# Feed-forward residual moved from accumulated identity matmuls in the ffn2 bank to PE transposes, with an SBUF copy and a Pool bias add

A Trainium2 kernel in raw Bass, reviewed for correctness before it was run.

## The reference

~~~python
import numpy as np
import jax
import jax.numpy as jnp
def _softmax(x, axis=-1):
    return jax.nn.softmax(x, axis=axis)
def _gelu(x):
    return jax.nn.gelu(x, approximate=True)
def _silu(x):
    return jax.nn.silu(x)
def _sigmoid(x):
    return jax.nn.sigmoid(x)
def _layernorm(x, axis=-1, eps=1e-05):
    m = jnp.mean(x, axis=axis, keepdims=True)
    v = jnp.var(x, axis=axis, keepdims=True)
    return (x - m) / jnp.sqrt(v + eps)
def _scatter_add(tgt, idx, src, axis=0):
    return tgt.at[idx].add(src)
def _segment_sum(src, seg, n):
    return jax.ops.segment_sum(src, seg, n)
kernel_name = 'mk_adj_resnorm_d2_adj_r2_8d173a'
def setup_inputs(seed: int=0):
    np.random.seed(seed)
    _w = jnp.asarray
    def _rec_inputs():
        import jax
        import jax.numpy as jnp
        _gk = jax.random.key(seed)
        x = 7.22e-05 + 1 * jax.random.normal(jax.random.fold_in(_gk, 1), (64, 128, 256), jnp.float32)
        _a = jax.random.bernoulli(jax.random.fold_in(_gk, 2), 0.125, (128, 128))
        _a = jnp.logical_or(_a, jnp.swapaxes(_a, -1, -2))
        _a = jnp.logical_or(_a, jnp.eye(128, dtype=bool))
        adj = _a.astype(jnp.int32)
        return (x, adj)
    x, adj = _rec_inputs()
    def _L0_gnn_setup():
        import jax, jax.numpy as jnp
        import numpy as np
        LEAKY_ALPHA = 0.01
        NEG_INF = -1000000000.0
        LN_EPS = 1e-05
        def _gat_heads(x, adj, W, a):
            O = W.shape[-1]
            Wh = jnp.einsum('bnf,hfo->bhno', x, W)
            f1 = jnp.einsum('bhno,ho->bhn', Wh, a[:, :O])
            f2 = jnp.einsum('bhno,ho->bhn', Wh, a[:, O:])
            e = f1[:, :, :, None] + f2[:, :, None, :]
            e = jnp.where(e > 0, e, LEAKY_ALPHA * e)
            e = jnp.where(adj[None, None] > 0, e, NEG_INF)
            attn = jax.nn.softmax(e, axis=-1)
            return jnp.einsum('bhnm,bhmo->bhno', attn, Wh)
        key = jax.random.key(seed)
        ks = jax.random.split(key, 10)
        B, N, F_in, F_hid, H, F_out, D_ff = (8, 1024, 256, 256, 4, 256, 256)
        s = 0.05
        return {'enc_inputs': jax.random.normal(ks[0], (B, N, F_in), jnp.float32), 'adj': jax.random.randint(ks[1], (N, N), 0, 2, jnp.int32), 'W_heads': jax.random.normal(ks[2], (H, F_in, F_hid), jnp.float32) * s, 'a_heads': jax.random.normal(ks[3], (H, 2 * F_hid), jnp.float32) * s, 'W_out': jax.random.normal(ks[4], (H * F_hid, F_out), jnp.float32) * s, 'a_out': jax.random.normal(ks[5], (2 * F_out,), jnp.float32) * s, 'w1': jax.random.normal(ks[6], (F_out, D_ff), jnp.float32) * s, 'b1': jnp.zeros((D_ff,), jnp.float32), 'w2': jax.random.normal(ks[7], (D_ff, F_out), jnp.float32) * s, 'b2': jnp.zeros((F_out,), jnp.float32), 'ln_gamma': jnp.ones((F_out,), jnp.float32), 'ln_beta': jnp.zeros((F_out,), jnp.float32)}
    _L0_gnn_all = _L0_gnn_setup()
    _L0_gnn_in = {k: v for k, v in _L0_gnn_all.items() if k in ('W_heads', 'a_heads', 'W_out', 'a_out', 'w1', 'b1', 'w2', 'b2', 'ln_gamma', 'ln_beta')}
    del _L0_gnn_all
    def _L1_gnn_setup():
        import jax, jax.numpy as jnp
        import numpy as np
        D_MODEL = 256
        NUM_HEADS = 8
        D_HEAD = D_MODEL // NUM_HEADS
        B, N = (4, 1024)
        key = jax.random.key(seed)
        ks = jax.random.split(key, 10)
        s = 1.0 / np.sqrt(D_MODEL)
        inp = {'h': jax.random.normal(ks[0], (B, N, D_MODEL), dtype=jnp.float32), 'adj': jax.random.randint(ks[1], (N, N), 0, 2, dtype=jnp.int32), 'Wq': jax.random.uniform(ks[2], (D_MODEL, D_MODEL), jnp.float32, -s, s), 'bq': jax.random.uniform(ks[3], (D_MODEL,), jnp.float32, -s, s), 'Wk': jax.random.uniform(ks[4], (D_MODEL, D_MODEL), jnp.float32, -s, s), 'bk': jax.random.uniform(ks[5], (D_MODEL,), jnp.float32, -s, s), 'Wv': jax.random.uniform(ks[6], (D_MODEL, D_MODEL), jnp.float32, -s, s), 'bv': jax.random.uniform(ks[7], (D_MODEL,), jnp.float32, -s, s), 'Wo': jax.random.uniform(ks[8], (D_MODEL, D_MODEL), jnp.float32, -s, s), 'bo': jax.random.uniform(ks[9], (D_MODEL,), jnp.float32, -s, s)}
        return inp
    _L1_gnn_all = _L1_gnn_setup()
    _L1_gnn_in = {k: v for k, v in _L1_gnn_all.items() if k in ('Wq', 'bq', 'Wk', 'bk', 'Wv', 'bv', 'Wo', 'bo')}
    del _L1_gnn_all
    return {'x': x, 'adj': adj, 'L0_gnn_W_heads': _L0_gnn_in['W_heads'], 'L0_gnn_a_heads': _L0_gnn_in['a_heads'], 'L0_gnn_W_out': _L0_gnn_in['W_out'], 'L0_gnn_a_out': _L0_gnn_in['a_out'], 'L0_gnn_w1': _L0_gnn_in['w1'], 'L0_gnn_b1': _L0_gnn_in['b1'], 'L0_gnn_w2': _L0_gnn_in['w2'], 'L0_gnn_b2': _L0_gnn_in['b2'], 'L0_gnn_ln_gamma': _L0_gnn_in['ln_gamma'], 'L0_gnn_ln_beta': _L0_gnn_in['ln_beta'], 'L1_gnn_Wq': _L1_gnn_in['Wq'], 'L1_gnn_bq': _L1_gnn_in['bq'], 'L1_gnn_Wk': _L1_gnn_in['Wk'], 'L1_gnn_bk': _L1_gnn_in['bk'], 'L1_gnn_Wv': _L1_gnn_in['Wv'], 'L1_gnn_bv': _L1_gnn_in['bv'], 'L1_gnn_Wo': _L1_gnn_in['Wo'], 'L1_gnn_bo': _L1_gnn_in['bo']}
def reference(x, adj, L0_gnn_W_heads, L0_gnn_a_heads, L0_gnn_W_out, L0_gnn_a_out, L0_gnn_w1, L0_gnn_b1, L0_gnn_w2, L0_gnn_b2, L0_gnn_ln_gamma, L0_gnn_ln_beta, L1_gnn_Wq, L1_gnn_bq, L1_gnn_Wk, L1_gnn_bk, L1_gnn_Wv, L1_gnn_bv, L1_gnn_Wo, L1_gnn_bo):
    import jax
    import jax.numpy as jnp
    def _L0_gnn_ref(enc_inputs, adj, W_heads, a_heads, W_out, a_out, w1, b1, w2, b2, ln_gamma, ln_beta):
        import jax, jax.numpy as jnp
        import numpy as np
        LEAKY_ALPHA = 0.01
        NEG_INF = -1000000000.0
        LN_EPS = 1e-05
        def _gat_heads(x, adj, W, a):
            O = W.shape[-1]
            Wh = jnp.einsum('bnf,hfo->bhno', x, W)
            f1 = jnp.einsum('bhno,ho->bhn', Wh, a[:, :O])
            f2 = jnp.einsum('bhno,ho->bhn', Wh, a[:, O:])
            e = f1[:, :, :, None] + f2[:, :, None, :]
            e = jnp.where(e > 0, e, LEAKY_ALPHA * e)
            e = jnp.where(adj[None, None] > 0, e, NEG_INF)
            attn = jax.nn.softmax(e, axis=-1)
            return jnp.einsum('bhnm,bhmo->bhno', attn, Wh)
        B, N, _ = enc_inputs.shape
        h = jax.nn.elu(_gat_heads(enc_inputs, adj, W_heads, a_heads))
        h = jnp.transpose(h, (0, 2, 1, 3)).reshape(B, N, -1)
        out = _gat_heads(h, adj, W_out[None], a_out[None])[:, 0]
        out = jax.nn.elu(out)
        ffn = jnp.maximum(out @ w1 + b1, 0.0) @ w2 + b2
        y = ffn + out
        mu = jnp.mean(y, axis=-1, keepdims=True)
        var = jnp.var(y, axis=-1, keepdims=True)
        return (y - mu) / jnp.sqrt(var + LN_EPS) * ln_gamma + ln_beta
    def _L1_gnn_ref(h, adj, Wq, bq, Wk, bk, Wv, bv, Wo, bo):
        import jax, jax.numpy as jnp
        import numpy as np
        D_MODEL = 256
        NUM_HEADS = 8
        D_HEAD = D_MODEL // NUM_HEADS
        B, N = (4, 1024)
        b, n, _ = h.shape
        def split_heads(x):
            return x.reshape(b, n, NUM_HEADS, D_HEAD).transpose(0, 2, 1, 3)
        q = split_heads(h @ Wq.T + bq)
        k = split_heads(h @ Wk.T + bk)
        v = split_heads(h @ Wv.T + bv)
        scale = 1.0 / np.sqrt(D_HEAD)
        scores = jnp.einsum('bhqd,bhkd->bhqk', q, k) * scale
        mask = (adj == 0)[None, None, :, :]
        scores = jnp.where(mask, -jnp.inf, scores)
        attn = jax.nn.softmax(scores, axis=-1)
        out = jnp.einsum('bhqk,bhkd->bhqd', attn, v)
        out = out.transpose(0, 2, 1, 3).reshape(b, n, D_MODEL)
        return out @ Wo.T + bo
    x = _layernorm(x + _L0_gnn_ref(x, adj, L0_gnn_W_heads, L0_gnn_a_heads, L0_gnn_W_out, L0_gnn_a_out, L0_gnn_w1, L0_gnn_b1, L0_gnn_w2, L0_gnn_b2, L0_gnn_ln_gamma, L0_gnn_ln_beta), axis=-1)
    x = _layernorm(x + _L1_gnn_ref(x, adj, L1_gnn_Wq, L1_gnn_bq, L1_gnn_Wk, L1_gnn_bk, L1_gnn_Wv, L1_gnn_bv, L1_gnn_Wo, L1_gnn_bo), axis=-1)
    return x
_drawn_inputs = setup_inputs
def setup_inputs(seed=0):
    import zlib
    import numpy as np
    out = dict(_drawn_inputs(seed))
    spreads = {'L0_gnn_b1': (0.0, 0.1),
     'L0_gnn_b2': (0.0, 0.1),
     'L0_gnn_ln_gamma': (1.0, 0.2),
     'L0_gnn_ln_beta': (0.0, 0.1)}
    factors = {'L1_gnn_Wq': 5.308,
     'L1_gnn_bq': 8.0,
     'L1_gnn_Wk': 5.319,
     'L1_gnn_bk': 8.0,
     'L1_gnn_bv': 2.913}
    for name, (base, spread) in spreads.items():
        noise = np.random.default_rng([zlib.crc32(name.encode()), seed]).standard_normal(out[name].shape)
        drawn = base * np.exp(spread * noise) if base else spread * noise
        out[name] = jnp.asarray(drawn.astype(out[name].dtype))
    for name, factor in factors.items():
        out[name] = (out[name] * factor).astype(out[name].dtype)
    return out
~~~

## The kernel before

This version passed the check below.

Parts that the change does not touch are left out, as marked.

~~~python
from contextlib import ExitStack
import concourse.bass as bass
from concourse import mybir
F32 = mybir.dt.float32
F32R = mybir.dt.float32r
BF16 = mybir.dt.bfloat16
I32 = mybir.dt.int32
ALU = mybir.AluOpType
ACT = mybir.ActivationFunctionType
AX = mybir.AxisListType.X
P = 128
F = 256
KC = F // P
G = 2
HA = 4
O1 = HA * F
K1 = O1 // P
HM = 8
DH = F // HM
RT = P // DH
OB = HM // RT
MASKED = -1e11
SLOPE = 0.01
EPS = 1e-5
LAGS = {"X": 0, "A": 1, "B": 2, "D": 3, "C": 4, "E": 5}
LOW = 32
PRODUCTS = [
    ("add_scores_0", "b5", "A", "leaky_0"), ("add_scores_1", "b6", "A", "leaky_1"),
    ("proj", "b7", "E", "y2_ready"), ("qk_scores_0", "d0", "C", "qk_sub_0"), ("qk_scores_1", "d1", "C", "qk_sub_1"),
    ("ffn1", "b4", "D", "hid_high"), ("wh2_0", "b5", "B", "wh2_ready_0"), ("v", "b6", "C", "v_ready"),
    ("ffn2", "b4", "D", "y_ready"), ("wh2_1", "b7", "B", "wh2_ready_1"), ("wh_0", "d0", "A", "wh_ready_0"),
    ("wh_1", "d1", "A", "wh_ready_1"), ("p_t_0", "b5", "A", "p_t_ready_0"), ("p_t_1", "b6", "A", "p_t_ready_1"),
    ("qk_probs_t_0", "d0", "C", "qk_pt_ready_0"), ("f2_t", "b4", "B", "f2_t_ready"), ("gat_0", "d1", "A", "gat_ready_0"),
    ("x1_t", "b7", "D", "x1_t_low"), ("add2_scores", "b4", "B", "leaky2"), ("qk_probs_t_1", "d0", "C", "qk_pt_ready_1"),
    ("f_t", "b5", "X", "f_t_low"), ("q", "b7", "D", "q_ready"), ("mha_t", "b6", "C", "mha_t_low"),
    ("gat_1", "d0", "A", "gat_ready_1"), ("p2_t", "b4", "B", "p2_t_ready"), ("k", "b5", "D", "k_ready"),
    ("gat2", "b4", "B", "gat2_ready"),
]
PLACE = {product: place for product, place, _, _ in PRODUCTS}
class Count:
    def __init__(self, base, step=0, turn=None):
        self.base, self.step, self.turn = base, step, turn
    def first(self, n):
        return self.turn is None and self.base == n
    def plus(self, n):
# ... lines 46 to 52 left out
def build(nc, x, xT, adj, W_heads, W_headsT, a_heads, W_out, W_outT, a_out, w1, b1, w2, b2, ln_gamma, ln_beta,
          WqT, bq, WkT, bk, WvT, bv, WoT, bo, eye, pick, pick2, out):
    NB = x.shape[0]
    NG = NB // G
    FULL = LAGS["E"] + 3
    TURNS = (NG - FULL) // 2
# ... lines 59 to 61 left out
    with ExitStack() as ctx:
        def sb(name, shape, dt=F32):
            return ctx.enter_context(nc.sbuf_tensor(name, shape, dt))
# ... lines 65 to 67 left out
        wf_w = parts("wf_w", [P, KC, P])
        wo_w = parts("wo_w", [P, K1, F + 2])
        w1_w = parts("w1_w", [P, KC, F])
        w2_w = parts("w2_w", [P, KC, F])
        wq_w = parts("wq_w", [P, KC, F])
        wk_w = parts("wk_w", [P, KC, F])
        wv_w = parts("wv_w", [P, KC, F])
        wp_w = parts("wp_w", [P, KC, F])
        ident = sb("ident", [P, P])
        ident_r = sb("ident_r", [P, P], F32R)
        ident_b = sb("ident_b", [P, P], BF16)
        mask4 = sb("mask4", [P, 4, P], BF16)
        pick_r = sb("pick_r", [LOW + 2 * HA, 2 * HA, P], F32R)
        pick2_f = sb("pick2_f", [4, 2, P])
        pick2_r = sb("pick2_r", [4, 2, P], F32R)
        ones_r = sb("ones_r", [P, P], F32R)
        colsum = sb("colsum", [P, F + 2])
        gamma_r = sb("gamma_r", [P, F])
        beta_r = sb("beta_r", [P, F])
# ... lines 87 to 110 left out
        add2_max = sb("add2_max", [P, G])
        add2_sum = sb("add2_sum", [P, G])
        add2_rec = sb("add2_rec", [P, G])
        add2_pt = sb("add2_pt", [P, G, P])
        shared = sb("shared", [P, K1 * (F + 2)])
        gat2_e = shared[:, 0:512].rearrange("p (k b n) -> p k b n", k=KC, b=G)
        gat2_g = shared[:, 512:1024].rearrange("p (k b n) -> p k b n", k=KC, b=G)
        y2 = shared[:, 1024:2048].rearrange("p (a b n) -> p a b n", a=2, b=G)
        gat2_gp = parts("gat2_gp", [P, KC, G, P])
        hid = sb("hid", [P, KC, G, P])
        hid_p = parts("hid_p", [P, KC, G, P])
        y = sb("y", [P, G, F])
        stats = sb("stats", [P, G, 6])
        mv = sb("mv", [P, G, 2])
        vare = sb("vare", [P, G])
        rstd = sb("rstd", [P, G])
        x_res = sb("x_res", [P, 2, G, F])
        xb = sb("xb", [P, G, F])
        stats1 = sb("stats1", [P, G, 6])
# ... lines 130 to 170 left out
        bank = {"d0": ctx.enter_context(nc.psum_tensor("d0", [P, 1024], F32)),
                "d1": ctx.enter_context(nc.psum_tensor("d1", [P, 1024], F32))}
        for name in ("b4", "b5", "b6", "b7"):
            bank[name] = ctx.enter_context(nc.psum_tensor(name, [P, 512], F32))
        def at(product):
            return bank[PLACE[product]]
        by_name = {}
        def sems(names):
            new = {n: ctx.enter_context(nc.semaphore(n)) for n in names.split()}
            by_name.update(new)
            return new
        pe_done = sems("ffn1_done f_t_done qk_scores_done_0 qk_scores_done_1 ffn2_done add_scores_done_0 "
                    "add_scores_done_1 wh2_done_0 wh2_done_1 wh_done_0 wh_done_1 f2_t_done add2_scores_done "
                    "p2_t_done qk_probs_t_done_0 qk_probs_t_done_1 p_t_done_0 p_t_done_1 x1_t_done gat2_done "
                    "gat_done_0 gat_done_1 q_done k_done mha_t_done v_done proj_done")
        act_done = sems("x_t_high hid_ready hid_high f_t_high qk_exp_0 qk_exp_1 add_exp wh_ready_0 wh_ready_1 add2_exp "
                     "p2_t_ready qk_pt_ready_0 qk_pt_ready_1 p_t_ready_0 p_t_ready_1 x1_t_high gat2_exp gat2_high "
                     "slope_0 slope_1 slope2 gat_exp_0 gat_exp_1 q_ready k_ready mha_t_high v_ready gat_high_0 out_ready")
        dve_done = sems("x_t_low hid_low f_t_low qk_max_0 qk_max_1 qk_sub_0 qk_sub_1 y_ready y_stats y_mv "
                     "leaky_0 leaky_1 add_max_ready add_sub y_scaled y_added y1_stats y1_mv wh2_ready_0 wh2_ready_1 "
                     "f2_high f2_low add_sum_ready add_rec_ready add_norm x1_ready f2_t_ready leaky2 "
                     "add2_max_ready add2_sub add2_sum_ready add2_rec_ready add2_norm x1_t_low gat2_ready "
                     "gat2_low qk_sum_ready_0 qk_sum_ready_1 qk_rec_ready_0 qk_rec_ready_1 gat_ready_0 gat_ready_1 "
                     "gat_high_1 mha_t_low y2_ready y2_stats y2_mv")
        pool_done = sems("xb_ready vare_ready rstd_ready vare1_ready rstd1_ready vare2_ready rstd2_ready shift2_ready minus_mean2 x1b_ready "
                      "gat_low_0 gat_low_1 qk_norm_0 qk_norm_1")
        gat_high = [act_done["gat_high_0"], dve_done["gat_high_1"]]
        x_landed = [ctx.enter_context(nc.semaphore(f"x_landed_{i}")) for i in range(2)]
        xres_landed = [ctx.enter_context(nc.semaphore(f"xres_landed_{i}")) for i in range(2)]
        stored = [ctx.enter_context(nc.semaphore(f"stored_{i}")) for i in range(2)]
        prepared = sems("heads_t_landed heads_landed masks_landed out_landed small_landed pool_constants head_scores "
                        "head_scores_copied wf_high wf_parts idents_ready mask_ready wh_high wh_low out_scores "
                        "out_scores_copied wo_high wo_parts ones_ready sums_done b1_ready small_high small_low")
        def flat(t, names):
            return t.rearrange(f"p {names} -> p ({names})")
# ... lines 206 to 219 left out
        def _(sp):
# ... lines 221 to 224 left out
            def body(g, live, it):
# ... lines 226 to 243 left out
                if "B" in live:
                    par = g["B"].base % 2
                    if g["B"].base >= 2:
                        sp.wait_ge(pool_done["xb_ready"], g["B"].plus(-1).value())
                    sp.dma_start(x_res[:, par], x_groups[:, g["B"].value()]).then_inc(xres_landed[par], 16)
                if "E" in live:
                    par = g["E"].base % 2
                    sp.wait_ge(act_done["out_ready"], g["E"].plus(1).value())
                    sp.dma_start(out_groups[:, g["E"].value()], out_s[:, par]).then_inc(stored[par], 16)
            iterations(sp, body)
# ... lines 254 to 256 left out
        def _(pe):
            def read(product, it):
                ring = [p for p in PRODUCTS if p[1] == PLACE[product]]
                here = [p[0] for p in ring].index(product)
# ... lines 261 to 273 left out
            mm.then_inc(prepared["head_scores"], 1)
            def split_product(dst, lhs, rhs):
                n = len(lhs[0])
                for k in range(n):
                    for i, (a, b) in enumerate(((0, 0), (0, 1), (1, 0))):
                        mm = pe.matmul(dst, lhs[a][k], rhs[b][k], start=(k == 0 and i == 0),
                                       stop=(k == n - 1 and i == 2))
                return mm
            def chunks(pair, index):
                return [[index(t, k) for k in range(KC)] for t in pair]
            def body(g, live, it):
                X, A, B, D, C, E = [stage in live for stage in "XABDCE"]
                n_x, n_a, n_b, n_d, n_c, n_e = [g[stage].plus(1).value() for stage in "XABDCE"]
                if it.first(1):
                    pe.wait_ge(prepared["idents_ready"], 5)
                    pe.wait_ge(prepared["mask_ready"], 1)
                if it.first(2):
                    pe.wait_ge(prepared["wo_parts"], 1)
                    pe.wait_ge(dve_done["gat_ready_0"], 1)
                    for part in wo_w:
                        for k in range(K1):
                            mm = pe.matmul(bank["d1"][:, 0:F + 2], ones_r[:], part[:, k, :], start=(k == 0 and part is wo_w[0]),
                                           stop=(k == K1 - 1 and part is wo_w[1]))
                    mm.then_inc(prepared["sums_done"], 1)
# ... lines 298 to 305 left out
                if A:
                    pe.wait_ge(dve_done["f_t_low"], n_a)
                    for hp in range(HA // 2):
                        pe.wait_ge(*read(f"add_scores_{hp}", it))
                        ps = at(f"add_scores_{hp}")
                        by_graph = ps[:].rearrange("p (h b m) -> p b h m", h=2, b=G)
# ... lines 312 to 320 left out
                def qk_scores(ob):
                    halves = [at("qk_scores_0"), at("qk_scores_1")]
                    tiles = [halves[r // 2][:, (r % 2) * 512:(r % 2 + 1) * 512] for r in range(RT)]
                    for b in range(G):
                        j = ob * G + b
                        for r in range(RT):
# ... lines 327 to 329 left out
                            if j == OB * G - 1 and r == 1:
                                mm.then_inc(pe_done["qk_scores_done_0"], 1)
                    return mm
                if C:
                    pe.wait_ge(act_done["q_ready"], n_c)
                    pe.wait_ge(act_done["k_ready"], n_c)
                    for half in range(2):
                        pe.wait_ge(*read(f"qk_scores_{half}", it))
                        for r in range(2):
                            pe.matmul(at(f"qk_scores_{half}")[:, r * 512:(r + 1) * 512], ident_b[:],
                                      mask4[:].rearrange("p a n -> p (a n)"), start=True, stop=True)
                    qk_scores(0)
                if E:
                    pe.wait_ge(*read("proj", it))
                    ps = at("proj")
                    pe.wait_ge(act_done["mha_t_high"], n_e)
                    pe.wait_ge(dve_done["mha_t_low"], n_e)
                    for b in range(G):
# ... lines 348 to 350 left out
                if C:
                    qk_scores(1).then_inc(pe_done["qk_scores_done_1"], 1)
                if D:
                    pe.wait_ge(*read("ffn1", it))
                    ps = at("ffn1")
                    pe.wait_ge(act_done["gat2_high"], n_d)
                    pe.wait_ge(dve_done["gat2_low"], n_d)
                    for fc in range(KC):
                        mm = split_product(ps[:, fc * F:(fc + 1) * F],
                                           chunks(w1_w, lambda t, k: t[:, k, fc * P:(fc + 1) * P]),
                                           chunks(gat2_gp, lambda t, k: t[:, k].rearrange("p b n -> p (b n)")))
                    mm.then_inc(pe_done["ffn1_done"], 1)
                def wh2_product(b):
                    pe.wait_ge(*read(f"wh2_{b}", it))
                    ps = at(f"wh2_{b}")
                    pe.wait_ge(gat_high[b], n_b)
                    pe.wait_ge(pool_done[f"gat_low_{b}"], n_b)
                    mm = split_product(ps[:, 0:F + 2], [[t[:, b, k, :] for k in range(K1)] for t in gat_gp],
                                       [[t[:, k, :] for k in range(K1)] for t in wo_w])
                    mm.then_inc(pe_done[f"wh2_done_{b}"], 1)
                if B:
                    wh2_product(0)
                if C:
                    pe.wait_ge(*read("v", it))
                    ps = at("v")
                    for b in range(G):
                        mm = split_product(ps[:, b * F:(b + 1) * F], chunks(x1_t, lambda t, k: t[:, k, b, :]),
                                           chunks(wv_w, lambda t, k: t[:, k, :]))
                    mm.then_inc(pe_done["v_done"], 1)
                if D:
                    pe.wait_ge(*read("ffn2", it))
                    ps = at("ffn2")
                    pe.wait_ge(dve_done["hid_low"], n_d)
                    for b in range(G):
                        split_product(ps[:, b * F:(b + 1) * F], chunks(hid_p, lambda t, k: t[:, k, b, :]),
                                      chunks(w2_w, lambda t, k: t[:, k, :]))
                        for oc in range(KC):
                            for part in gat2_gp:
                                mm = pe.matmul(ps[:, b * F + oc * P:b * F + (oc + 1) * P], part[:, oc, b, :], ident_r[:],
                                               start=False, stop=(part is gat2_gp[1]),
                                               skip_group_check=True)
                    mm.then_inc(pe_done["ffn2_done"], 1)
                if B:
                    wh2_product(1)
                def wh_product(b):
                    pe.wait_ge(*read(f"wh_{b}", it))
                    ps = at(f"wh_{b}")
                    for half in range(2):
                        cols = slice(half * 512, (half + 1) * 512)
                        mm = split_product(ps[:, cols], chunks(x_t, lambda t, k: t[:, k, b, :]),
# ... lines 401 to 404 left out
                if it.first(2):
                    pe.wait_ge(prepared["b1_ready"], 1)
                if A:
                    wh_product(0)
                if A:
                    pe.wait_ge(dve_done["add_norm"], n_a)
                    for hp in range(HA // 2):
                        pe.wait_ge(*read(f"p_t_{hp}", it))
                        ps = at(f"p_t_{hp}")
                        for h in range(2):
# ... lines 415 to 420 left out
                def qk_probs_transposed(half):
                    pe.wait_ge(*read(f"qk_probs_t_{half}", it))
                    ps = at(f"qk_probs_t_{half}")
                    pe.wait_ge(pool_done[f"qk_norm_{half}"], n_c)
                    for r in range(2):
                        for j in range(OB * G):
# ... lines 427 to 431 left out
                if B:
                    pe.wait_ge(*read("f2_t", it))
                    ps = at("f2_t")
                    pe.wait_ge(dve_done["f2_low"], n_b)
# ... lines 436 to 533 left out
        def _(act):
            act.dma_start(a_cols[:], a_heads).then_inc(prepared["heads_t_landed"], 16)
            act.dma_start(adj_s[:], adj).then_inc(prepared["masks_landed"], 16)
            act.dma_start(ident[:], eye).then_inc(prepared["masks_landed"], 16)
            act.dma_start(pick_f, pick).then_inc(prepared["masks_landed"], 16)
            act.dma_start(pick2_f[:], pick2).then_inc(prepared["masks_landed"], 16)
            act.dma_start(ao_cols[:], a_out).then_inc(prepared["out_landed"], 16)
            def body(g, live, it):
                X, A, B, D, C, E = [stage in live for stage in "XABDCE"]
                n_x, n_a, n_b, n_d, n_c, n_e = [g[stage].plus(1).value() for stage in "XABDCE"]
                if it.first(3):
                    act.wait_ge(prepared["b1_ready"], 1)
                if A:
                    for hp in range(HA // 2):
# ... lines 548 to 554 left out
                if D:
                    act.wait_ge(pe_done["ffn1_done"], n_d)
                    for fc in range(KC):
                        a = act.activation(hid[:, fc].rearrange("p b n -> p (b n)"), at("ffn1")[:, fc * F:(fc + 1) * F],
                                           ACT.Relu, bias=b1_c[:, fc:fc + 1])
                    a.then_inc(act_done["hid_ready"], 1)
                    for fc in range(KC):
                        a = act.activation(hid_p[0][:, fc].rearrange("p b n -> p (b n)"), at("ffn1")[:, fc * F:(fc + 1) * F],
                                           ACT.Relu, bias=b1_c[:, fc:fc + 1])
                    a.then_inc(act_done["hid_high"], 1)
                def qk_exp(half):
                    act.wait_ge(dve_done[f"qk_sub_{half}"], n_c)
                    t = qk_p[:, 2 * half:2 * half + 2].rearrange("p r o b m -> p (r o b m)")
                    act.activation(t, t, ACT.Exp, scale=float(DH) ** -0.5).then_inc(act_done[f"qk_exp_{half}"], 1)
                if C:
                    qk_exp(0)
                if C:
                    act.wait_ge(pe_done["v_done"], n_c)
                    act.activation(v_s[:].rearrange("p b h d -> p (b h d)"), at("v")[:], ACT.Copy)\
                        .then_inc(act_done["v_ready"], 1)
                    qk_exp(1)
                def wh_copy(b):
                    act.wait_ge(pe_done[f"wh_done_{b}"], n_a)
                    a = act.activation(wh[:, b, :], at(f"wh_{b}")[:], ACT.Copy, bias=1.0)
                    a.then_inc(act_done[f"wh_ready_{b}"], 1)
                if it.first(1):
                    act.wait_ge(prepared["wh_low"], 1)
                if it.first(2):
                    act.wait_ge(prepared["small_landed"], small_all)
                    for i, (_, pair) in enumerate(small_w):
                        act.activation(pair[0][:], small_stage(i), ACT.Copy).then_inc(prepared["small_high"], 1)
                if A:
                    wh_copy(0)
# ... lines 588 to 595 left out
                def qk_probs_copy(half):
                    act.wait_ge(pe_done[f"qk_probs_t_done_{half}"], n_c)
                    act.activation(qk_pt[:, 2 * half:2 * half + 2].rearrange("p r o b m -> p (r o b m)"),
                                   at(f"qk_probs_t_{half}")[:], ACT.Copy).then_inc(act_done[f"qk_pt_ready_{half}"], 1)
                if C:
                    qk_probs_copy(0)
                if X:
                    par = g["X"].base % 2
                    act.wait_ge(x_landed[par], g["X"].half().plus(1).times(16).value())
                    act.activation(x_t[0][:].rearrange("p k b n -> p (k b n)"), x_in[:, par], ACT.Copy)\
                        .then_inc(act_done["x_t_high"], 1)
                if it.first(0):
                    act.wait_ge(prepared["masks_landed"], 16 * 4)
                    act.activation(ident_r[:], ident[:], ACT.Copy).then_inc(prepared["idents_ready"], 1)
                    act.activation(ident_b[:], ident[:], ACT.Copy).then_inc(prepared["idents_ready"], 1)
                    act.activation(pick_r[:], pick_f, ACT.Copy).then_inc(prepared["idents_ready"], 1)
                    act.activation(pick2_r[:], pick2_f[:], ACT.Copy).then_inc(prepared["idents_ready"], 1)
                    act.wait_ge(prepared["pool_constants"], 5)
                    act.activation(ones_r[:], ones, ACT.Copy).then_inc(prepared["idents_ready"], 1)
                    act.wait_ge(prepared["heads_landed"], 16 * KC)
                    act.activation(flat(wh_w[0][:], "k n"), stage_w, ACT.Copy).then_inc(prepared["wh_high"], 1)
                if D:
                    act.wait_ge(pe_done["x1_t_done"], n_d)
                    act.activation(x1_t[0][:].rearrange("p k b n -> p (k b n)"), at("x1_t")[:], ACT.Copy)\
                        .then_inc(act_done["x1_t_high"], 1)
                if B:
                    act.wait_ge(pe_done["add2_scores_done"], n_b)
                    act.activation(flat(add2_p[:], "b m"), at("add2_scores")[:, 0:G * P], ACT.Copy, scale=SLOPE)\
                        .then_inc(act_done["slope2"], 1)
                if A:
                    act.wait_ge(pe_done["gat_done_0"], n_a)
                    act.activation(gat_e[:, 0, :], at("gat_0")[:], ACT.Exp, bias=-1.0).then_inc(act_done["gat_exp_0"], 1)
                if it.first(1):
                    act.wait_ge(prepared["out_scores_copied"], 1)
                    act.activation(wo_w[0][:], stage_wo, ACT.Copy).then_inc(prepared["wo_high"], 1)
                if C:
                    qk_probs_copy(1)
                if X:
                    act.wait_ge(pe_done["f_t_done"], n_x)
                    act.activation(f_t[:].rearrange("p b n -> p (b n)"), at("f_t")[0:LOW + 2 * HA, 0:G * P], ACT.Copy)\
                        .then_inc(act_done["f_t_high"], 1)
# ... lines 637 to 640 left out
                if A:
                    act.wait_ge(dve_done["gat_ready_0"], n_a)
                    act.activation(flat(gat_gp[0][:, 0], "k n"), gat_g[:, 0], ACT.Copy).then_inc(act_done["gat_high_0"], 1)
                def add_bias(name, dst, bias):
                    act.wait_ge(pe_done[f"{name}_done"], n_d)
                    for ob in range(OB):
                        a = act.activation(dst[:, ob].rearrange("p b n -> p (b n)"), at(name)[:, ob * F:(ob + 1) * F],
# ... lines 648 to 670 left out
                if E:
                    par = g["E"].base % 2
                    act.wait_ge(pool_done["shift2_ready"], n_e)
                    if g["E"].base >= 2:
                        act.wait_ge(stored[par], g["E"].half().times(16).value())
                    for b in range(G):
                        a = act.activation(out_s[:, par, b], y2[:, par, b], ACT.Identity, bias=shift2[:, b:b + 1],
                                           scale=rstd2[:, b:b + 1])
                    a.then_inc(act_done["out_ready"], 1)
                if B:
                    act.wait_ge(dve_done["gat2_ready"], n_b)
                    act.activation(gat2_gp[0][:], gat2_g, ACT.Copy).then_inc(act_done["gat2_high"], 1)
            iterations(act, body)
        @block.gpsimd
        def _(pool):
            pool.memset(stage_f[:], 0.0).then_inc(prepared["pool_constants"], 1)
            pool.memset(ones, 1.0).then_inc(prepared["pool_constants"], 1)
            pool.memset(power[:], -0.5).then_inc(prepared["pool_constants"], 1)
            pool.memset(eps[:], EPS).then_inc(prepared["pool_constants"], 1)
            pool.memset(zero[:], 0.0).then_inc(prepared["pool_constants"], 1)
            pool.wait_ge(prepared["wh_high"], 1)
            pool.tensor_tensor(flat(wh_w[1][:], "k n"), stage_w, flat(wh_w[0][:], "k n").bitcast(F32), ALU.subtract)\
                .then_inc(prepared["wh_low"], 1)
            pool.wait_ge(prepared["pool_constants"], 5)
            def inverse_deviation(var, vare, var_ready, vare_ready, rstd, rstd_ready, n):
                pool.wait_ge(var_ready, n)
                pool.tensor_tensor(vare[:], var, eps[:], ALU.add).then_inc(vare_ready, 1)
                pool.wait_ge(vare_ready, n)
                pool.tensor_tensor(rstd[:], vare[:], power[:], ALU.pow).then_inc(rstd_ready, 1)
            def body(g, live, it):
                A, D, C, E = ("A" in live), ("D" in live), ("C" in live), ("E" in live)
                n_a, n_d, n_c, n_e = [g[stage].plus(1).value() for stage in "ADCE"]
                if it.first(2):
                    for i, (_, pair) in enumerate(small_w):
                        pool.wait_ge(prepared["small_high"], i + 1)
                        pool.tensor_tensor(pair[1][:], small_stage(i), pair[0][:].bitcast(F32), ALU.subtract)\
                            .then_inc(prepared["small_low"], 1)
                def qk_normalise(half):
                    pool.wait_ge(act_done[f"qk_exp_{half}"], n_c)
                    pool.wait_ge(dve_done[f"qk_rec_ready_{half}"], n_c)
                    t = qk_p[:, 2 * half:2 * half + 2].rearrange("p r o b m -> p (r o b) m")
                    rec = flat(qk_rec[:, 2 * half:2 * half + 2], "r j")
                    pool.tensor_tensor(t, t, rec.unsqueeze(2).broadcast_to([P, 2 * OB * G, P]), ALU.mult)\
                        .then_inc(pool_done[f"qk_norm_{half}"], 1)
                if D:
                    par = g["D"].base % 2
                    pool.wait_ge(xres_landed[par], g["D"].half().plus(1).times(16).value())
                    for b in range(G):
                        p = pool.tensor_tensor(xb[:, b], x_res[:, par, b], beta_r[:], ALU.add)
                    p.then_inc(pool_done["xb_ready"], 1)
                    inverse_deviation(mv[:, :, 1], vare, dve_done["y_mv"], pool_done["vare_ready"], rstd, pool_done["rstd_ready"], n_d)
                if C:
                    qk_normalise(0)
                if D:
                    inverse_deviation(mv1[:, :, 1], vare1, dve_done["y1_mv"], pool_done["vare1_ready"], rstd1,
                                      pool_done["rstd1_ready"], n_d)
                if C:
                    qk_normalise(1)
                if D:
                    par = g["D"].base % 2
                    pool.wait_ge(dve_done["x1_ready"], n_d)
                    for b in range(G):
                        p = pool.tensor_tensor(x1b[:, par, b], x1[:, b], bo_r[:], ALU.add)
                    p.then_inc(pool_done["x1b_ready"], 1)
                if E:
                    if g["E"].base >= 1:
                        pool.wait_ge(act_done["out_ready"], g["E"].value())
                    inverse_deviation(mv2[:, g["E"].base % 2, :, 1], vare2, dve_done["y2_mv"], pool_done["vare2_ready"],
                                      rstd2, pool_done["rstd2_ready"], n_e)
                    pool.tensor_tensor(minus_mean2[:], zero[:], mv2[:, g["E"].base % 2, :, 0], ALU.subtract)\
                        .then_inc(pool_done["minus_mean2"], 1)
                    pool.wait_ge(pool_done["minus_mean2"], n_e)
                    pool.wait_ge(pool_done["rstd2_ready"], n_e)
                    pool.tensor_tensor(shift2[:], minus_mean2[:], rstd2[:], ALU.mult).then_inc(pool_done["shift2_ready"], 1)
                if A:
                    for b in range(G):
                        pool.wait_ge(gat_high[b], n_a)
                        pool.tensor_tensor(gat_gp[1][:, b].rearrange("p k n -> p (k n)"), gat_g[:, b, :],
                                           gat_gp[0][:, b].rearrange("p k n -> p (k n)").bitcast(F32), ALU.subtract)\
                            .then_inc(pool_done[f"gat_low_{b}"], 1)
            iterations(pool, body)
        @block.vector
        def _(dve):
# ... lines 754 to 770 left out
                d.then_inc(ready, 1)
            def mean_variance(mv, stats, ready):
                for b in range(G):
                    d = dve.bn_aggr(mv[:, b], stats[:, b])
                d.then_inc(ready, 1)
            def body(g, live, it):
                X, A, B, D, C, E = [stage in live for stage in "XABDCE"]
                n_x, n_a, n_b, n_d, n_c, n_e = [g[stage].plus(1).value() for stage in "XABDCE"]
                if it.first(1):
                    dve.wait_ge(prepared["idents_ready"], 3)
                if it.first(2):
                    dve.wait_ge(prepared["sums_done"], 1)
                    dve.tensor_scalar(colsum[:, 0:F], bank["d1"][:, 0:F], -1.0, None, ALU.add)
                    dve.tensor_copy(colsum[:, F:F + 2], bank["d1"][:, F:F + 2])
                    dve.wait_ge(prepared["sums_done"], 2)
                    dve.tensor_scalar(b2_r[:], b2_r[:], -1.0, None, ALU.add)
                    dve.tensor_tensor(b1_c[:], b1_c[:], bank["d1"][:, 512:512 + KC], ALU.subtract).then_inc(prepared["b1_ready"], 1)
                    dve.wait_ge(prepared["b1_ready"], 1)
                if A:
                    for hp in range(HA // 2):
# ... lines 791 to 814 left out
                if E:
                    par = g["E"].base % 2
                    dve.wait_ge(pe_done["proj_done"], n_e)
                    dve.wait_ge(pool_done["x1b_ready"], n_e)
                    dve.tensor_tensor(y2[:, par], at("proj")[:].rearrange("p (b n) -> p b n", b=G), x1b[:, par],
                                      ALU.add).then_inc(dve_done["y2_ready"], 1)
                    dve.wait_ge(dve_done["y2_ready"], n_e)
                    row_stats(y2[:, par], stats2, dve_done["y2_stats"])
                if D:
                    dve.wait_ge(act_done["hid_high"], n_d)
                    dve.tensor_tensor(flat(hid_p[1][:], "k b n"), flat(hid[:], "k b n"),
                                      flat(hid_p[0][:], "k b n").bitcast(F32), ALU.subtract).then_inc(dve_done["hid_low"], 1)
                if A:
                    dve.wait_ge(act_done["add_exp"], n_a)
                    p3 = add_p[:].rearrange("p h b m -> p (h b) m")
                    dve.tensor_reduce(add_sum[:], p3, AX, ALU.add).then_inc(dve_done["add_sum_ready"], 1)
                def qk_sums(half):
                    dve.wait_ge(act_done[f"qk_exp_{half}"], n_c)
                    t = qk_p[:, 2 * half:2 * half + 2].rearrange("p r o b m -> p (r o b) m")
                    dve.tensor_reduce(flat(qk_sum[:, 2 * half:2 * half + 2], "r j"), t, AX, ALU.add)\
                        .then_inc(dve_done[f"qk_sum_ready_{half}"], 1)
                    dve.wait_ge(dve_done[f"qk_sum_ready_{half}"], n_c)
                    dve.reciprocal(flat(qk_rec[:, 2 * half:2 * half + 2], "r j"), flat(qk_sum[:, 2 * half:2 * half + 2], "r j"))\
                        .then_inc(dve_done[f"qk_rec_ready_{half}"], 1)
                if C:
                    qk_less_max(1)
                if D:
                    dve.wait_ge(pe_done["ffn2_done"], n_d)
                    dve.tensor_tensor(y[:], at("ffn2")[:].rearrange("p (b n) -> p b n", b=G),
                                      b2_r[:].unsqueeze(1).broadcast_to([P, G, F]), ALU.add).then_inc(dve_done["y_ready"], 1)
                    dve.wait_ge(dve_done["y_ready"], n_d)
                    row_stats(y, stats, dve_done["y_stats"])
                    dve.wait_ge(dve_done["y_stats"], n_d)
                if A:
                    dve.wait_ge(dve_done["add_sum_ready"], n_a)
                    dve.reciprocal(add_rec[:], add_sum[:]).then_inc(dve_done["add_rec_ready"], 1)
                if D:
                    mean_variance(mv, stats, dve_done["y_mv"])
                if A:
# ... lines 854 to 864 left out
                if D:
                    dve.wait_ge(pool_done["rstd_ready"], n_d)
                    for b in range(G):
                        d = dve.scalar_tensor_tensor(out=y[:, b], in0=y[:, b], scalar=mv[:, b, 0:1], in1=gamma_r[:],
                                                     op0=ALU.subtract, op1=ALU.mult)
                    d.then_inc(dve_done["y_scaled"], 1)
                    dve.wait_ge(dve_done["y_scaled"], n_d)
                    for b in range(G):
                        d = dve.scalar_tensor_tensor(out=y[:, b], in0=y[:, b], scalar=rstd[:, b:b + 1], in1=xb[:, b],
                                                     op0=ALU.mult, op1=ALU.add)
                    d.then_inc(dve_done["y_added"], 1)
                    dve.wait_ge(dve_done["y_added"], n_d)
                    row_stats(y, stats1, dve_done["y1_stats"])
                    dve.wait_ge(dve_done["y1_stats"], n_d)
                if B:
                    wh2_values(1)
# ... lines 881 to 966 left out
def kernel(x, adj, L0_gnn_W_heads, L0_gnn_a_heads, L0_gnn_W_out, L0_gnn_a_out, L0_gnn_w1, L0_gnn_b1, L0_gnn_w2,
# ... lines 968 to 994 left out
    for name, a in arrays.items():
        a = np.ascontiguousarray(a)
        feeds[f"in_{name}"] = a
        args[name] = nc.dram_tensor(f"in_{name}", a.shape, mybir.dt.from_np(a.dtype), kind="ExternalInput").ap()
    out = nc.dram_tensor("out_x", tuple(np.shape(x)), F32, kind="ExternalOutput").ap()
# ... lines 1000 to 1002 left out
~~~

## The change

The sixteen-matmul identity tail that accumulated `gat2_gp` into the ffn2 bank for each group's two graphs is replaced by four fp32 transposes of `gat2_g`, placed in a free turn of bank b7. ScalarE copies the result to a new SBUF tile `h_res`, and GpSimd adds `b2_r` to it while the tensor engine continues. VectorE then forms `y` with one add of the ffn2 bank and `h_res`. `ident_r` has no use left, so it is removed and the `idents_ready` thresholds drop by one.

~~~diff
--- before.py
+++ after.py
@@ -26,9 +26,10 @@
 LOW = 32
 PRODUCTS = [
     ("add_scores_0", "b5", "A", "leaky_0"), ("add_scores_1", "b6", "A", "leaky_1"),
     ("proj", "b7", "E", "y2_ready"), ("qk_scores_0", "d0", "C", "qk_sub_0"), ("qk_scores_1", "d1", "C", "qk_sub_1"),
-    ("ffn1", "b4", "D", "hid_high"), ("wh2_0", "b5", "B", "wh2_ready_0"), ("v", "b6", "C", "v_ready"),
+    ("ffn1", "b4", "D", "hid_high"), ("wh2_0", "b5", "B", "wh2_ready_0"), ("h_t", "b7", "D", "h_t_ready"),
+    ("v", "b6", "C", "v_ready"),
     ("ffn2", "b4", "D", "y_ready"), ("wh2_1", "b7", "B", "wh2_ready_1"), ("wh_0", "d0", "A", "wh_ready_0"),
     ("wh_1", "d1", "A", "wh_ready_1"), ("p_t_0", "b5", "A", "p_t_ready_0"), ("p_t_1", "b6", "A", "p_t_ready_1"),
     ("qk_probs_t_0", "d0", "C", "qk_pt_ready_0"), ("f2_t", "b4", "B", "f2_t_ready"), ("gat_0", "d1", "A", "gat_ready_0"),
     ("x1_t", "b7", "D", "x1_t_low"), ("add2_scores", "b4", "B", "leaky2"), ("qk_probs_t_1", "d0", "C", "qk_pt_ready_1"),
@@ -73,9 +74,8 @@
         wk_w = parts("wk_w", [P, KC, F])
         wv_w = parts("wv_w", [P, KC, F])
         wp_w = parts("wp_w", [P, KC, F])
         ident = sb("ident", [P, P])
-        ident_r = sb("ident_r", [P, P], F32R)
         ident_b = sb("ident_b", [P, P], BF16)
         mask4 = sb("mask4", [P, 4, P], BF16)
         pick_r = sb("pick_r", [LOW + 2 * HA, 2 * HA, P], F32R)
         pick2_f = sb("pick2_f", [4, 2, P])
@@ -116,8 +116,9 @@
         gat2_e = shared[:, 0:512].rearrange("p (k b n) -> p k b n", k=KC, b=G)
         gat2_g = shared[:, 512:1024].rearrange("p (k b n) -> p k b n", k=KC, b=G)
         y2 = shared[:, 1024:2048].rearrange("p (a b n) -> p a b n", a=2, b=G)
         gat2_gp = parts("gat2_gp", [P, KC, G, P])
+        h_res = sb("h_res", [P, G, F])
         hid = sb("hid", [P, KC, G, P])
         hid_p = parts("hid_p", [P, KC, G, P])
         y = sb("y", [P, G, F])
         stats = sb("stats", [P, G, 6])
@@ -178,23 +179,23 @@
         def sems(names):
             new = {n: ctx.enter_context(nc.semaphore(n)) for n in names.split()}
             by_name.update(new)
             return new
-        pe_done = sems("ffn1_done f_t_done qk_scores_done_0 qk_scores_done_1 ffn2_done add_scores_done_0 "
+        pe_done = sems("h_t_done ffn1_done f_t_done qk_scores_done_0 qk_scores_done_1 ffn2_done add_scores_done_0 "
                     "add_scores_done_1 wh2_done_0 wh2_done_1 wh_done_0 wh_done_1 f2_t_done add2_scores_done "
                     "p2_t_done qk_probs_t_done_0 qk_probs_t_done_1 p_t_done_0 p_t_done_1 x1_t_done gat2_done "
                     "gat_done_0 gat_done_1 q_done k_done mha_t_done v_done proj_done")
         act_done = sems("x_t_high hid_ready hid_high f_t_high qk_exp_0 qk_exp_1 add_exp wh_ready_0 wh_ready_1 add2_exp "
                      "p2_t_ready qk_pt_ready_0 qk_pt_ready_1 p_t_ready_0 p_t_ready_1 x1_t_high gat2_exp gat2_high "
-                     "slope_0 slope_1 slope2 gat_exp_0 gat_exp_1 q_ready k_ready mha_t_high v_ready gat_high_0 out_ready")
+                     "slope_0 slope_1 slope2 gat_exp_0 gat_exp_1 q_ready k_ready mha_t_high v_ready gat_high_0 out_ready h_t_ready")
         dve_done = sems("x_t_low hid_low f_t_low qk_max_0 qk_max_1 qk_sub_0 qk_sub_1 y_ready y_stats y_mv "
                      "leaky_0 leaky_1 add_max_ready add_sub y_scaled y_added y1_stats y1_mv wh2_ready_0 wh2_ready_1 "
                      "f2_high f2_low add_sum_ready add_rec_ready add_norm x1_ready f2_t_ready leaky2 "
                      "add2_max_ready add2_sub add2_sum_ready add2_rec_ready add2_norm x1_t_low gat2_ready "
                      "gat2_low qk_sum_ready_0 qk_sum_ready_1 qk_rec_ready_0 qk_rec_ready_1 gat_ready_0 gat_ready_1 "
                      "gat_high_1 mha_t_low y2_ready y2_stats y2_mv")
         pool_done = sems("xb_ready vare_ready rstd_ready vare1_ready rstd1_ready vare2_ready rstd2_ready shift2_ready minus_mean2 x1b_ready "
-                      "gat_low_0 gat_low_1 qk_norm_0 qk_norm_1")
+                      "h_ready gat_low_0 gat_low_1 qk_norm_0 qk_norm_1")
         gat_high = [act_done["gat_high_0"], dve_done["gat_high_1"]]
         x_landed = [ctx.enter_context(nc.semaphore(f"x_landed_{i}")) for i in range(2)]
         xres_landed = [ctx.enter_context(nc.semaphore(f"xres_landed_{i}")) for i in range(2)]
         stored = [ctx.enter_context(nc.semaphore(f"stored_{i}")) for i in range(2)]
@@ -284,9 +285,9 @@
             def body(g, live, it):
                 X, A, B, D, C, E = [stage in live for stage in "XABDCE"]
                 n_x, n_a, n_b, n_d, n_c, n_e = [g[stage].plus(1).value() for stage in "XABDCE"]
                 if it.first(1):
-                    pe.wait_ge(prepared["idents_ready"], 5)
+                    pe.wait_ge(prepared["idents_ready"], 4)
                     pe.wait_ge(prepared["mask_ready"], 1)
                 if it.first(2):
                     pe.wait_ge(prepared["wo_parts"], 1)
                     pe.wait_ge(dve_done["gat_ready_0"], 1)
@@ -369,8 +370,17 @@
                                        [[t[:, k, :] for k in range(K1)] for t in wo_w])
                     mm.then_inc(pe_done[f"wh2_done_{b}"], 1)
                 if B:
                     wh2_product(0)
+                if D:
+                    pe.wait_ge(*read("h_t", it))
+                    ps = at("h_t")
+                    pe.wait_ge(dve_done["gat2_ready"], n_d)
+                    for b in range(G):
+                        for oc in range(KC):
+                            c = b * F + oc * P
+                            mm = pe.transpose(ps[:, c:c + P], gat2_g[:, oc, b, :], ident[:])
+                    mm.then_inc(pe_done["h_t_done"], 1)
                 if C:
                     pe.wait_ge(*read("v", it))
                     ps = at("v")
                     for b in range(G):
@@ -381,15 +391,10 @@
                     pe.wait_ge(*read("ffn2", it))
                     ps = at("ffn2")
                     pe.wait_ge(dve_done["hid_low"], n_d)
                     for b in range(G):
-                        split_product(ps[:, b * F:(b + 1) * F], chunks(hid_p, lambda t, k: t[:, k, b, :]),
-                                      chunks(w2_w, lambda t, k: t[:, k, :]))
-                        for oc in range(KC):
-                            for part in gat2_gp:
-                                mm = pe.matmul(ps[:, b * F + oc * P:b * F + (oc + 1) * P], part[:, oc, b, :], ident_r[:],
-                                               start=False, stop=(part is gat2_gp[1]),
-                                               skip_group_check=True)
+                        mm = split_product(ps[:, b * F:(b + 1) * F], chunks(hid_p, lambda t, k: t[:, k, b, :]),
+                                           chunks(w2_w, lambda t, k: t[:, k, :]))
                     mm.then_inc(pe_done["ffn2_done"], 1)
                 if B:
                     wh2_product(1)
                 def wh_product(b):
@@ -567,8 +572,12 @@
                     t = qk_p[:, 2 * half:2 * half + 2].rearrange("p r o b m -> p (r o b m)")
                     act.activation(t, t, ACT.Exp, scale=float(DH) ** -0.5).then_inc(act_done[f"qk_exp_{half}"], 1)
                 if C:
                     qk_exp(0)
+                if D:
+                    act.wait_ge(pe_done["h_t_done"], n_d)
+                    act.activation(h_res[:].rearrange("p b n -> p (b n)"), at("h_t")[:], ACT.Copy)\
+                        .then_inc(act_done["h_t_ready"], 1)
                 if C:
                     act.wait_ge(pe_done["v_done"], n_c)
                     act.activation(v_s[:].rearrange("p b h d -> p (b h d)"), at("v")[:], ACT.Copy)\
                         .then_inc(act_done["v_ready"], 1)
@@ -605,9 +614,8 @@
                     act.activation(x_t[0][:].rearrange("p k b n -> p (k b n)"), x_in[:, par], ACT.Copy)\
                         .then_inc(act_done["x_t_high"], 1)
                 if it.first(0):
                     act.wait_ge(prepared["masks_landed"], 16 * 4)
-                    act.activation(ident_r[:], ident[:], ACT.Copy).then_inc(prepared["idents_ready"], 1)
                     act.activation(ident_b[:], ident[:], ACT.Copy).then_inc(prepared["idents_ready"], 1)
                     act.activation(pick_r[:], pick_f, ACT.Copy).then_inc(prepared["idents_ready"], 1)
                     act.activation(pick2_r[:], pick2_f[:], ACT.Copy).then_inc(prepared["idents_ready"], 1)
                     act.wait_ge(prepared["pool_constants"], 5)
@@ -704,8 +712,10 @@
                     for i, (_, pair) in enumerate(small_w):
                         pool.wait_ge(prepared["small_high"], i + 1)
                         pool.tensor_tensor(pair[1][:], small_stage(i), pair[0][:].bitcast(F32), ALU.subtract)\
                             .then_inc(prepared["small_low"], 1)
+                if it.first(3):
+                    pool.wait_ge(prepared["b1_ready"], 1)
                 def qk_normalise(half):
                     pool.wait_ge(act_done[f"qk_exp_{half}"], n_c)
                     pool.wait_ge(dve_done[f"qk_rec_ready_{half}"], n_c)
                     t = qk_p[:, 2 * half:2 * half + 2].rearrange("p r o b m -> p (r o b) m")
@@ -717,8 +727,12 @@
                     pool.wait_ge(xres_landed[par], g["D"].half().plus(1).times(16).value())
                     for b in range(G):
                         p = pool.tensor_tensor(xb[:, b], x_res[:, par, b], beta_r[:], ALU.add)
                     p.then_inc(pool_done["xb_ready"], 1)
+                    pool.wait_ge(act_done["h_t_ready"], n_d)
+                    for b in range(G):
+                        p = pool.tensor_tensor(h_res[:, b], h_res[:, b], b2_r[:], ALU.add)
+                    p.then_inc(pool_done["h_ready"], 1)
                     inverse_deviation(mv[:, :, 1], vare, dve_done["y_mv"], pool_done["vare_ready"], rstd, pool_done["rstd_ready"], n_d)
                 if C:
                     qk_normalise(0)
                 if D:
@@ -776,9 +790,9 @@
             def body(g, live, it):
                 X, A, B, D, C, E = [stage in live for stage in "XABDCE"]
                 n_x, n_a, n_b, n_d, n_c, n_e = [g[stage].plus(1).value() for stage in "XABDCE"]
                 if it.first(1):
-                    dve.wait_ge(prepared["idents_ready"], 3)
+                    dve.wait_ge(prepared["idents_ready"], 2)
                 if it.first(2):
                     dve.wait_ge(prepared["sums_done"], 1)
                     dve.tensor_scalar(colsum[:, 0:F], bank["d1"][:, 0:F], -1.0, None, ALU.add)
                     dve.tensor_copy(colsum[:, F:F + 2], bank["d1"][:, F:F + 2])
@@ -839,10 +853,11 @@
                 if C:
                     qk_less_max(1)
                 if D:
                     dve.wait_ge(pe_done["ffn2_done"], n_d)
-                    dve.tensor_tensor(y[:], at("ffn2")[:].rearrange("p (b n) -> p b n", b=G),
-                                      b2_r[:].unsqueeze(1).broadcast_to([P, G, F]), ALU.add).then_inc(dve_done["y_ready"], 1)
+                    dve.wait_ge(pool_done["h_ready"], n_d)
+                    dve.tensor_tensor(y[:], at("ffn2")[:].rearrange("p (b n) -> p b n", b=G), h_res[:], ALU.add)\
+                        .then_inc(dve_done["y_ready"], 1)
                     dve.wait_ge(dve_done["y_ready"], n_d)
                     row_stats(y, stats, dve_done["y_stats"])
                     dve.wait_ge(dve_done["y_stats"], n_d)
                 if A:
~~~

## The check

The check is the build for the chip, then a run in the instruction-level simulator with its race detector on. The run must end, and the outputs must be finite and agree with the reference within bounds. The ways it can end:

A. it passes
B. a data race: two accesses to the same memory (SBUF, PSUM or DRAM) that nothing orders, a PSUM bank conflict among them
C. a semaphore race: a wait that different increments can meet, or an increment or clear that is not ordered with a wait and can change what the wait sees
D. deadlock or hang: instructions wait on each other for ever, whether the build finds the cycle, the simulator stops, or the run times out
E. NaN or inf turns up in an output or on the way
F. wrong values: finite, but they differ from the reference by more than the check allows
G. a read of memory that was never written or still holds another tile's data, or an access out of bounds
H. the build refuses the kernel: no space, an operand or instruction that the hardware rules do not allow, or a check of the builder such as low-precision accumulation
I. the chip stops the program with an error

## The review, before the run

**Bank b7.** The ring becomes proj, h_t, wh2_1, x1_t, q, which is the order in which PE issues them.
- In steady state h_t waits for proj's `y2_ready`, and wh2_1 waits for `h_t_ready`.
- Start-up, trip 3: proj is not live. h_t also waits `gat2_ready` for group 0, which DVE signals after reading group 0's wh2_1, so the last bank user is finished.
- Trip 4: the previous user is q. PE has already passed `pe.wait_ge(act_done["q_ready"], n_c)` earlier in that trip.
- Drain, trip 34: wh2_1 is absent between h_t and x1_t. x1_t needs `x1`, which needs `y`, `h_ready` and `h_t_ready`, so ACT's read of the bank is over.

**`gat2_g`.** DVE writes it in stage B, and PE now reads it one trip later behind `pe.wait_ge(dve_done["gat2_ready"], n_d)`. The next overwrite is by DVE late in that trip. DVE has by then passed `dve.wait_ge(pool_done["h_ready"], n_d)`, which follows `h_t_ready` and `h_t_done`. `y2` uses columns 1024:2048 of `shared` and `gat2_g` uses 512:1024, so they do not overlap.

**`h_res`, a single buffer.** ACT writes, Pool updates in place, DVE reads; `h_t_ready` and `h_ready` order these. For reuse, PE's f2_t in the previous trip waited ffn2's `y_ready` on b4. B is live in trips 3 to 33, which covers every earlier D trip. `h_t_done` for group n therefore implies that DVE has read group n-1.

**Deadlock.**
- h_t needs y2 from DVE. Before y2, DVE cannot depend on ffn2 or any later PE product, because ffn2 needs `hid_low`, which follows y2.
- ACT waits for h_t between `qk_exp(0)` and the v copy. `qk_exp(1)` already needed `qk_sub_1`, which DVE issues after y2, so DVE could not have needed later ACT work before y2. Only the v copy moves behind the new wait, and its natural consumer is PE.
- Pool's new wait precedes `inverse_deviation`. Nothing leading to `h_t_ready` needs Pool work later in the same trip; wh2_0 uses `gat_low_0` from the trip before.

**Counts.** ACT now increments `idents_ready` four times: `ident_b`, `pick_r`, `pick2_r`, `ones_r`. PE waits for 4. DVE's 3 becomes 2, still the point after `pick_r`. `h_t_done`, `h_t_ready` and `h_ready` each rise by one per D trip against `n_d`.

**`b2_r`.** DVE subtracts 1 in trip 2 because the residual carries ELU plus 1. Pool is a new reader and waits `b1_ready` at `it.first(3)`, the first live D trip. The increment sits on a later DVE instruction than the `b2_r` update. FULL is 8, so trip 3 is unrolled and the condition fires.

**Layout and operand rules.** `gat2_g[:, oc, b, :]` is features by nodes. Its transpose goes to columns `b * F + oc * P`, the same place as the old identity product. The four transposes fill all 512 columns. Source, identity and destination are fp32. DVE's add has one PSUM and one SBUF input, which the PSUM page of the Trainium skill permits, and GpSimd touches SBUF only.

**ffn2 accumulation.** Each graph's group now starts and stops inside `split_product`. The second start clears written bits but not the finished first half's data.

**Numerics.** The residual is transposed in full fp32 instead of being rebuilt from high and low parts, so it should be at least as accurate.

**Least trusted place.** The removal of `ident_r` and the shifted `idents_ready` count are the weakest point, since parts of SP, PE and DVE are not shown. A remaining use of the tile would fail the build, and a remaining wait for 5 would hang. SBUF grows by 2048 - 512 = 1536 bytes per partition, and the aliasing through `shared` suggests that space has been watched. A rough sum of the tiles leaves several KiB.

Chances: A 87%, B 4%, C 1%, D 3%, E 0.5%, F 1.5%, G 0.5%, H 2%, I 0.5%.

Forecast: A

## The result

The version passed the check.

## Which parts matter

Each of these was run through the same check:

- the change without its part at lines 721 to 844 (from `inverse_deviation(mv[:, :, 1], vare, dve_done["y_mv"], pool_done["vare`) of the kernel before: gave wrong values ("output 0 (64, 128, 256): relative error 5.501e-01 (under 2e-2 is asked for); farthest at (26, 94, 218): -2.4492411613464355 for 0.8378644585609436")

## Why

The left-out run decides one point. Without the part at lines 721 to 844, the output was wrong (relative error 5.501e-01). That part holds Pool's `h_res` update, the move of DVE's `idents_ready` wait from 3 to 2, DVE's wait for `h_ready` and the DVE line `dve.tensor_tensor(y[:], at("ffn2")[:].rearrange("p (b n) -> p b n", b=G), h_res[:], ALU.add)`. The matmuls that used to add the residual into ffn2 were already gone, so `y` became ffn2 plus `b2_r` alone. The new path is therefore the only carrier of the residual. Both halves of the change must land together. The slips below are reasoned from the code and were not run.

**Bank b7.**
- The table places h_t between proj and wh2_1 with release `h_t_ready`. PE issues the three in that order.
- Steady state: h_t waits for DVE's read of proj, and wh2_1 waits for ACT's copy of h_t.
- A table entry in a different order from PE's code would make a wait name the wrong reader, which can give a race or a hang.

**`gat2_g` read one trip later.**
- PE reads it behind `pe.wait_ge(dve_done["gat2_ready"], n_d)`.
- DVE's next write comes after `dve.wait_ge(pool_done["h_ready"], n_d)`. Pool reaches `h_ready` only after `h_t_ready`, and ACT reaches that only after `h_t_done`.
- A second order stands beside this chain: PE issues h_t before ffn2, and DVE's wait for `ffn2_done` precedes the same write. The left-out run lacked DVE's `h_ready` wait and ended in wrong values, not in a race.

**`h_res` with one buffer.**
- Within a trip, ACT writes, Pool updates in place and DVE reads, ordered by `h_t_ready` and `h_ready`.
- Across trips, f2_t follows ffn2 in the b4 ring, so PE waits for `y_ready` before f2_t. The next h_t comes later on PE.
- With NG = 32, B is live in trips 2 to 33 and D in trips 3 to 34. Every D trip that has a successor therefore has an f2_t to carry this order.

**`b2_r`.**
- DVE rewrites it in trip 2 with `dve.tensor_scalar(b2_r[:], b2_r[:], -1.0, None, ALU.add)`, which removes the +1 carried by the ELU residual.
- Pool waits for `b1_ready` in trip 3, its first D trip. PE's own `b1_ready` wait in trip 2 precedes h_t, so a second path through `h_t_ready` also orders this.
- Whether Pool's explicit wait is needed was not run.

**Counts.**
- Four `idents_ready` increments remain: `ident_b`, `pick_r`, `pick2_r`, `ones_r`. PE waits for 4.
- Leaving PE's wait at 5 would hang it in trip 1. DVE's old 3 was still reachable (the left-out run kept it and did not hang), so the move to 2 keeps the same point and does not prevent a hang.

**No cycle.**
- In DVE's code y2 stands before `hid_low`, and PE's ffn2 waits for `hid_low`. DVE therefore cannot need ffn2 or later PE work before it frees b7.
- ACT's new wait stands before the v copy and `qk_exp(1)`. The latter already needed `qk_sub_1`, which DVE issues after y2.
- An ACT wait placed before work that DVE needs ahead of y2 could have closed a cycle.

**Values.** The transposes land at `c = b * F + oc * P`, the columns the identity products used. Source, identity and destination are fp32.

The evidence does not settle whether each new wait is needed by itself. The ring's `read` helper is partly left out, so its start-up and drain behaviour is inferred from the pass. No timing is shown.

## On a chip

The pass leaves open any gain in time, and whether Pool's in-place add on `h_res` blocks or is blocked by VectorE on the SBUF port the two share; no chip run is shown. The SBUF page of the Trainium skill says a VectorE instruction with two SBUF inputs contends with a GpSimd instruction that reads SBUF, which costs time and not correctness. By the code shown, semaphores order h_t's accesses to b7 against its neighbours in the ring, so no new PSUM collision is expected.

## The review in hindsight

The forecast was right. The deciding step was the sentence "ffn2 needs `hid_low`, which follows y2". It rules out the most likely cycle through the new turn on b7. The second deciding step was the cross-trip argument for the single `h_res` buffer through f2_t's wait for `y_ready`, with B's live trips set against the earlier D trips.

Three points are weaker.
- "A rough sum of the tiles leaves several KiB" could not be worked out from the declarations printed; only the 1536-byte growth could. The build settled that the tiles fit.
- The stated intent speaks of a "sixteen-matmul identity tail". The removed loops run over G = 2, KC = 2 and two parts, which is eight matmuls per group.
- For `b2_r` the review gave only the new Pool wait and the position of its increment. It missed that PE's trip-2 wait for `b1_ready` orders the same access through `h_t_ready`.

None of these bears on the result. The review named the removal of `ident_r` and the `idents_ready` thresholds as the least trusted place. The count shown, four increments against a wait for 4, closes it for the lines printed.

## What to carry to other kernels

When an accumulated term is moved out of a PSUM group into its own buffer, check that the new consumer really adds it: the run without the consumer half ended without a hang and gave wrong values. Work out, for the bank's new turn and for the single buffer, which existing wait orders the next overwrite, including the trips where a neighbouring stage is not live. When an increment is removed, recount every threshold on that semaphore.
